# A change to a kernel

A Trainium2 kernel in Tile for eight cores. Each change is traced through the code before it is run; then its result is given, and at the end why.

## The inputs

From the reference program:

~~~python
kernel_name = 'mk_seq_preln_d1_jaxref_r4_5f5f25'
~~~

The reference program's inputs, by name, type and shape, before any split over the cores:

~~~text
L0_attn_x: bfloat16 [4, 512, 512]
L0_attn_W_in: bfloat16 [2048, 512]
L0_attn_conv_w: bfloat16 [1024, 1, 4]
L0_attn_conv_b: bfloat16 [1024]
L0_attn_W_out: bfloat16 [512, 1024]
L0_attn_W_mlp1: bfloat16 [2048, 512]
L0_attn_W_mlp2: bfloat16 [512, 2048]
L0_ffn_gate_w: bfloat16 [16, 512]
L0_ffn_gate_b: bfloat16 [16]
L0_ffn_w1: bfloat16 [16, 352, 512]
L0_ffn_b1: bfloat16 [16, 352]
L0_ffn_w2: bfloat16 [16, 512, 352]
L0_ffn_b2: bfloat16 [16, 512]
L0_ffn_w3: bfloat16 [16, 352, 512]
L0_ffn_b3: bfloat16 [16, 352]
L0_ffn_ws1: bfloat16 [704, 512]
L0_ffn_bs1: bfloat16 [704]
L0_ffn_ws2: bfloat16 [512, 704]
L0_ffn_bs2: bfloat16 [512]
L0_ffn_ws3: bfloat16 [704, 512]
L0_ffn_bs3: bfloat16 [704]
~~~

## The kernel

This version passes the check below.

~~~python
from contextlib import ExitStack
import ml_dtypes
import numpy as np
import concourse.bass as bass
from concourse import mybir
from concourse.kernels.custom_comms.operand import DstId, remote_transfer
from concourse.libnrt import PhysicalAddress, get_dma_mask_from_physical, logical_to_physical_core_id
BF = mybir.dt.bfloat16
F32 = mybir.dt.float32
I32 = mybir.dt.int32
AF = mybir.ActivationFunctionType
ALU = mybir.AluOpType
ACT = mybir.EngineType.Activation
DVE = mybir.EngineType.DVE
PE = mybir.EngineType.PE
POOL = mybir.EngineType.Pool
SP = mybir.EngineType.SP
P = 128
D = 512
T = 256
E = 16
H = 352
HS = 704
EPS = 1e-5
SLOTS = 6 * T
TABW = P + T + 2 * E + 4 + P + 1
PAD = 32
FIX = 8
def input_shard_spec():
    return {}
def kernel(tc, ins, outs):
    nc = tc.nc
    x_in = ins["L0_attn_x"][:].rearrange("b t d -> (b t) d")
    w_in = ins["L0_attn_W_in"]
    conv_w = ins["L0_attn_conv_w"]
    conv_b = ins["L0_attn_conv_b"]
    w_out = ins["L0_attn_W_out"]
    w_m1 = ins["L0_attn_W_mlp1"]
    w_m2 = ins["L0_attn_W_mlp2"]
    w1f = ins["L0_ffn_w1"][:].rearrange("e h d -> (e h) d")
    w3f = ins["L0_ffn_w3"][:].rearrange("e h d -> (e h) d")
    w2f = ins["L0_ffn_w2"][:].rearrange("e d h -> (e d) h")
    out = outs[0]
    ident_d = nc.inline_tensor(np.eye(P).astype(ml_dtypes.bfloat16), name="ident_tab")
    tab = np.zeros((P, TABW), np.float32)
    tab[:, 0:P] = np.triu(np.ones((P, P)))
    tab[:, P : P + T] = np.arange(1, T + 1)[None, :]
    tab[0:E, P + T : P + T + E] = np.triu(np.ones((E, E)), 1)
    tab[0:E, P + T + E : P + T + 2 * E] = np.eye(E)
    c0 = P + T + 2 * E
    for e in range(FIX, E):
        tab[e, c0 + (e - FIX) // 2] = 1.0
        tab[e, c0 + 4 + P] = (e - FIX) // 2
        for p in range(96):
            if p % E >= FIX and (p % E) // 2 == e // 2:
                tab[e, c0 + 4 + p] = 1.0
    place = np.zeros((P, 6), np.float32)
    place[:, 1] = np.arange(P) + 1
    for p in range(96):
        if p % E >= FIX:
            place[p, 0:2] = 2, p - p % E + FIX + p % 2 + 1
            place[p, 2:] = (np.arange(4) - (p % E - FIX) // 2) / 8
    place_d = nc.inline_tensor(place, name="place_tab")
    tab_d = nc.inline_tensor(tab.astype(ml_dtypes.bfloat16), name="route_tab")
    mask_d = nc.inline_tensor(
        np.repeat((np.arange(8) % 2).astype(np.float32)[:, None], 4, axis=1), name="halo_tab"
    )
    pid = nc.scalar.partition_id()
    with ExitStack() as st:
        const = st.enter_context(tc.sbuf_pool(name="const", bufs=1))
        wa = st.enter_context(tc.sbuf_pool(name="wa", bufs=1))
        we = st.enter_context(tc.sbuf_pool(name="we", bufs=2))
        act = st.enter_context(tc.sbuf_pool(name="act", bufs=1))
        work = st.enter_context(tc.sbuf_pool(name="work", bufs=3))
        ps_acc = st.enter_context(tc.psum_pool(name="ps_acc", bufs=2))
        ps_mm = st.enter_context(tc.psum_pool(name="ps_mm", bufs=1))
        xt = act.tile([P, 2, D], BF, name="xt", tag="xt")
        xv = x_in[bass.ds(pid * T, T), :].rearrange("(n p) d -> p n d", p=P)
        nc.scalar.dma_start(out=xt[:, 0, :], in_=xv[:, 0, :])
        xh = act.tile([4, D], BF, name="xh", tag="xh")
        nc.scalar.dma_start(out=xh[:], in_=x_in[bass.ds((pid // 2) * 512 + 252, 4), :])
        nc.scalar.dma_start(out=xt[:, 1, :], in_=xv[:, 1, :])
        hm = const.tile([4, 1], F32, name="hm")
        nc.scalar.dma_start(out=hm[:], in_=mask_d[bass.ds(pid, 1), :].rearrange("o p -> p o"))
        ident = const.tile([P, P], BF, name="ident")
        nc.gpsimd.dma_start(out=ident[:], in_=ident_d[:, :])
        banks = [ps_mm.tile([P, 512], F32, name=f"bank{i}") for i in range(6)]
        eps = const.tile([P, 1], F32, name="eps")
        nc.vector.memset(eps[:], EPS)
        warm = const.tile([P, 1], F32, name="warm")
        nc.scalar.activation(warm[:], eps[:], AF.Sqrt)
        idle = act.tile([P, 512], BF, name="idle", tag="sq")
        nc.vector.memset(idle[:], 0.0)
        for b in banks:
            nc.vector.memset(b[:], 0.0)
        for _ in range(18):
            nc.tensor.matmul(banks[0][:], idle[:, 0:P], idle[:], start=True, stop=True)
        silu = [act.tile([P, T], BF, name=f"silu{i}") for i in range(3)]
        for b in silu:
            nc.gpsimd.memset(b[:], 0.0)
        turn = [0]
        def bank():
            turn[0] += 1
            return banks[turn[0] % 6]
        def wtile(name, cols, rows):
            return wa.tile([P, cols, rows], BF, name=name, tag=name)
        wi = wtile("wi", 16, 512)
        for hf in range(2):
            for z in range(2):
                r0 = z * 1024 + hf * 512
                b0 = hf * 8 + z * 4
                nc.sync.dma_start_transpose(out=wi[:, b0 : b0 + 4, :], in_=w_in[r0 : r0 + 512, :])
        woT = wtile("woT", 8, 512)
        nc.sync.dma_start_transpose(out=woT[:], in_=w_out[:, :])
        m1T = wtile("m1T", 4, 2048)
        nc.sync.dma_start_transpose(out=m1T[:], in_=w_m1[:, :])
        m2T = wtile("m2T", 16, 512)
        nc.sync.dma_start_transpose(out=m2T[:], in_=w_m2[:, :])
        s1T = wtile("s1T", 4, HS)
        nc.sync.dma_start_transpose(out=s1T[:], in_=ins["L0_ffn_ws1"][:, :])
        s3T = wtile("s3T", 4, HS)
        nc.sync.dma_start_transpose(out=s3T[:], in_=ins["L0_ffn_ws3"][:, :])
        s2T = wtile("s2T", 6, 512)
        nc.sync.dma_start_transpose(out=s2T[:, 0:5, :], in_=ins["L0_ffn_ws2"][:, 0:640])
        nc.sync.dma_start_transpose(out=s2T[:, 5:6, :], in_=ins["L0_ffn_ws2"][:, 576:704])
        w1h, w3h, w2h = (ins[f"L0_ffn_w{i}"][:].tensor for i in (1, 3, 2))
        def buffers(e0):
            pool, tags = (wa, ("wi", "m1T", "woT")) if e0 == 8 else (we, ("w1T", "w3T", "w2T"))
            w1t = pool.tile([P, 4, 4 * H + PAD], BF, name=f"w1T{e0}", tag=tags[0])
            w3t = pool.tile([P, 4, 4 * H + PAD], BF, name=f"w3T{e0}", tag=tags[1])
            w2t = pool.tile([P, 3, 4 * D], BF, name=f"w2T{e0}", tag=tags[2])
            return w1t, w3t, w2t
        def load_four(e0):
            w1t, w3t, w2t = buffers(e0)
            for t, wf in ((w1t, w1f), (w3t, w3f)):
                nc.sync.dma_start_transpose(out=t[:, :, 0 : 4 * H], in_=wf[e0 * H : (e0 + 4) * H, :])
                nc.gpsimd.memset(t[:, :, 4 * H :], 0.0)
            nc.sync.dma_start_transpose(
                out=w2t[:], in_=bass.AP(w2h, e0 * D * H, [[H, 4 * D], [1, 3 * P]])
            )
            return [(w1t, w3t, w2t, j) for j in range(4)]
        def load_pairs(e0, pairs):
            w1t, w3t, w2t = buffers(e0)
            for j, g in zip((0, 2), pairs):
                lead = PAD if j == 0 else 0
                c0 = PAD + j * H
                for t, wh in ((w1t, w1h), (w3t, w3h)):
                    rows = bass.AP(wh, (FIX * H - lead) * D, [[2 * H * D, 4], [D, 2 * H + lead], [1, D]])
                    nc.sync.dma_start_transpose(
                        out=t[:, :, c0 - lead : c0 + 2 * H],
                        in_=rows[bass.ds(g, 1)].rearrange("o r d -> (o r) d"),
                    )
                rows = bass.AP(w2h, FIX * D * H - PAD, [[2 * D * H, 4], [H, 2 * D], [1, 3 * P]])
                nc.sync.dma_start_transpose(
                    out=w2t[:, :, j * D : (j + 2) * D],
                    in_=rows[bass.ds(g, 1)].rearrange("o r h -> (o r) h"),
                )
            return [(w1t, w3t, w2t, j) for j in range(4)]
        mv = act.tile([P, 3, 2], F32, name="mv")
        st6 = act.tile([P, 3, 6], F32, name="st6")
        nc.vector.memset(mv[:], 1.0)
        rows = const.tile([P, P], BF, name="rows")
        nc.vector.memset(rows[:], 0.0)
        minus_half = const.tile([P, 1], F32, name="minus_half")
        nc.vector.memset(minus_half[:], -0.5)
        sa = act.tile([P, 3], F32, name="sa")
        sb = act.tile([P, 3], F32, name="sb")
        sc = act.tile([P, 3], F32, name="sc")
        r1 = act.tile([P, 3], F32, name="r1")
        def stats(c, src, parts):
            nc.vector.bn_stats(out=st6[0:parts, c, :], in_=src)
            nc.vector.bn_aggr(out=mv[0:parts, c, :], in_=st6[0:parts, c, :])
        def roots(cs):
            nc.scalar.activation(sb[:, cs], mv[:, cs, 1], AF.Sqrt)
            nc.scalar.activation(sa[:, cs], mv[:, cs, 1], AF.Sqrt, bias=eps[:])
        def scales(cs):
            nc.vector.scalar_tensor_tensor(
                out=sc[:, cs], in0=sa[:, cs], scalar=float(1e-12 / np.sqrt(D)), in1=sb[:, cs],
                op0=ALU.mult, op1=ALU.max,
            )
            nc.vector.reciprocal(sc[:, cs], sc[:, cs])
        def flip(dst, src, kparts=P):
            bv = bank()[:].bitcast(BF)
            tp = bv[:, 0:512].rearrange("p (k t) -> p k t", k=4)
            for k in range(4):
                nc.tensor.transpose(
                    tp[:, k, 0:kparts], src[0:kparts, k * P : (k + 1) * P], ident[0:kparts, 0:kparts]
                )
            nc.vector.tensor_copy(dst, tp[:, :, 0:kparts])
        hT = act.tile([P, 4, T + 4], BF, name="hT", tag="hT")
        def first_h(n):
            h = work.tile([P, D], BF, name="h", tag="a1")
            nc.vector.tensor_scalar(
                out=h[:], in0=xt[:, n, :], scalar1=mv[:, 2 * n, 0:1], scalar2=sc[:, 2 * n : 2 * n + 1],
                op0=ALU.subtract, op1=ALU.mult,
            )
            return h
        rows_c = const.tile([8, P], BF, name="rows_c")
        nc.scalar.dma_start(out=rows_c[:], in_=conv_b[:].rearrange("(i p) -> i p", p=P))
        cwb = const.tile([P, 8, 4], BF, name="cwb")
        nc.scalar.dma_start(out=cwb[:], in_=conv_w[:].rearrange("(i p) o k -> p i (o k)", p=P))
        cw = const.tile([P, 8, 4], F32, name="cw")
        biasC = const.tile([P, 8], F32, name="biasC")
        hh = act.tile([4, D], BF, name="hh", tag="hh")
        with tc.manual_schedule(engines={DVE, ACT, PE}):
            stats(0, xt[:, 0, :], P)
            stats(1, xh[:], 4)
            roots(slice(0, 2))
            stats(2, xt[:, 1, :], P)
            scales(slice(0, 2))
            nc.vector.tensor_tensor(out=sc[0:4, 1:2], in0=sc[0:4, 1:2], in1=hm[:], op=ALU.mult)
            h0 = first_h(0)
            nc.vector.tensor_scalar(
                out=hh[:], in0=xh[:], scalar1=mv[0:4, 1, 0:1], scalar2=sc[0:4, 1:2],
                op0=ALU.subtract, op1=ALU.mult,
            )
            flip(hT[:, :, 4 : 4 + P], h0)
            flip(hT[:, :, 0:4], hh, 4)
            roots(slice(2, 3))
            nc.scalar.activation(warm[:], sa[:, 2:3], AF.Silu)
            nc.vector.tensor_copy(cw[:], cwb[:])
            bv = bank()[:].bitcast(BF)
            nc.tensor.transpose(bv[:, 0:8], rows_c[:], ident[0:8, 0:8])
            nc.vector.tensor_copy(biasC[:], bv[:, 0:8])
        scales(slice(2, 3))
        flip(hT[:, :, 4 + P : 4 + T], first_h(1))
        for bi, b in enumerate((ins["L0_ffn_b1"], ins["L0_ffn_b3"])):
            for i in range(3):
                r0 = bi * 48 + i * E
                hi, lo = min((i + 1) * P, H), max(i * P - PAD, 0)
                nc.gpsimd.dma_start(out=rows[r0 : r0 + FIX, 0 : hi - i * P], in_=b[0:FIX, i * P : hi])
                nc.gpsimd.dma_start(
                    out=rows[r0 + FIX : r0 + E, lo - i * P + PAD :], in_=b[FIX:E, lo : (i + 1) * P - PAD]
                )
        for bi, b in enumerate((ins["L0_ffn_bs1"], ins["L0_ffn_bs3"])):
            r0 = 96 + bi * 6
            nc.gpsimd.dma_start(
                out=rows[r0 : r0 + 5, :], in_=b[0:640].rearrange("(i p) -> i p", p=P)
            )
            nc.gpsimd.dma_start(
                out=rows[r0 + 5 : r0 + 6, :], in_=b[576:704].rearrange("(i p) -> i p", p=P)
            )
        gw = const.tile([E, D], BF, name="gw")
        nc.gpsimd.dma_start(out=gw[:], in_=ins["L0_ffn_gate_w"][:, :])
        gbb = const.tile([P, E], BF, name="gbb")
        nc.gpsimd.dma_start(
            out=gbb[:], in_=ins["L0_ffn_gate_b"][:].rearrange("(o e) -> o e", o=1).broadcast_to([P, E])
        )
        b2e = const.tile([E + 1, D], BF, name="b2e")
        nc.gpsimd.dma_start(out=b2e[0:E, :], in_=ins["L0_ffn_b2"][:, :])
        nc.gpsimd.dma_start(
            out=b2e[E : E + 1, :], in_=ins["L0_ffn_bs2"][:].rearrange("(o d) -> o d", o=1)
        )
        rt = const.tile([P, TABW], BF, name="rt")
        nc.gpsimd.dma_start(out=rt[:], in_=tab_d[:, :])
        tri, iota1, tab16 = rt[:, 0:P], rt[:, P : P + T], rt[0:E, P + T : P + T + 2 * E]
        c0 = P + T + 2 * E
        in_pair, same_pair, pair_no = rt[0:E, c0 : c0 + 4], rt[0:E, c0 + 4 : c0 + 4 + P], rt[0:E, c0 + 4 + P :]
        place_t = const.tile([P, 6], F32, name="place_t")
        nc.gpsimd.dma_start(out=place_t[:], in_=place_d[:, :])
        keep = const.tile([P, 2], F32, name="keep")
        nc.vector.memset(keep[:], 1.0)
        nc.vector.memset(keep[96:P, 0:1], 0.0)
        nc.vector.memset(keep[0:32, 1:2], 0.0)
        ones = const.tile([P, P], BF, name="ones")
        nc.vector.memset(ones[:], 1.0)
        biasT = const.tile([P, P], F32, name="biasT")
        y0 = act.tile([P, 2, D], F32, name="y0", tag="ya")
        sx = act.tile([P, 8, T], BF, name="sx", tag="sxg")
        g = act.tile([P, 8, T], BF, name="g")
        diag = act.tile([P, 32, P], BF, name="diag", tag="diag")
        def taps(i):
            for j in range(4):
                nc.vector.tensor_scalar(
                    out=diag[:, i * 4 + j, :], in0=ident[:], scalar1=cw[:, i, j : j + 1], scalar2=None,
                    op0=ALU.mult,
                )
        def xpart(i, n):
            pm = bank()
            for ii in range(2):
                c0 = ((i + ii) % 4) * P
                b0 = (i // 4) * 8
                for k in range(4):
                    nc.tensor.matmul(
                        pm[:, ii * 256 : ii * 256 + P + 4], wi[:, b0 + k, c0 : c0 + P],
                        hT[:, k, n * P : n * P + P + 4], start=(k == 0), stop=(k == 3),
                    )
            xs = work.tile([P, 2, P + 4], BF, name="xs", tag="xs")
            src = pm[:].rearrange("p (a t) -> p a t", a=2)[:, :, 0 : P + 4]
            if n == 0:
                nc.scalar.activation(xs[:], src, AF.Copy)
            else:
                nc.vector.tensor_copy(xs[:], src)
            return xs
        def conv(hf, n, xss):
            pc = bank()
            for ii in range(4):
                i = hf * 4 + ii
                for j in range(4):
                    nc.tensor.matmul(
                        pc[:, ii * P : (ii + 1) * P], diag[:, i * 4 + j, :],
                        xss[ii // 2][:, ii % 2, 1 + j : 1 + j + P], start=(j == 0), stop=(j == 3),
                    )
                nc.scalar.activation(
                    sx[:, i, n * P : (n + 1) * P], pc[:, ii * P : (ii + 1) * P], AF.Silu,
                    bias=biasC[:, i : i + 1],
                )
        def zpart(hf, n):
            pm = bank()
            for ii in range(4):
                for k in range(4):
                    nc.tensor.matmul(
                        pm[:, ii * P : (ii + 1) * P], wi[:, hf * 8 + 4 + k, ii * P : (ii + 1) * P],
                        hT[:, k, 4 + n * P : 4 + (n + 1) * P], start=(k == 0), stop=(k == 3),
                    )
            sz = work.tile([P, 4, P], BF, name="sz", tag="a1")
            nc.scalar.activation(sz[:].rearrange("p a t -> p (a t)"), pm[:], AF.Silu)
            return sz
        def gate(hf, n, sz):
            tok = slice(n * P, (n + 1) * P)
            nc.vector.tensor_tensor(
                out=g[:, hf * 4 : hf * 4 + 4, tok], in0=sx[:, hf * 4 : hf * 4 + 4, tok], in1=sz[:], op=ALU.mult
            )
        def win(n):
            for hf in range(2):
                xss = []
                for i in range(0, 4, 2):
                    if n == 0:
                        taps(4 * hf + i)
                        taps(4 * hf + i + 1)
                    xss.append(xpart(4 * hf + i, n))
                sz = zpart(hf, n)
                conv(hf, n, xss)
                gate(hf, n, sz)
        nb = act.tile([P, 2], F32, name="nb")
        x2 = act.tile([P, 2, D], F32, name="x2")
        ss2 = act.tile([P, 2], F32, name="ss2")
        h2T = act.tile([P, 4, T], BF, name="h2T", tag="h2T")
        def wout(n):
            pa = ps_acc.tile([P, 512], F32, name="pa", tag="acc")
            for k in range(8):
                nc.tensor.matmul(
                    pa[:], g[:, k, n * P : (n + 1) * P], woT[:, k, :], start=(k == 0), stop=(k == 7)
                )
            nc.vector.tensor_tensor(out=x2[:, n, :], in0=pa[:], in1=y0[:, n, :], op=ALU.add)
            sq = act.tile([P, D], BF, name="sq", tag="sq")
            nc.scalar.activation(sq[:], x2[:, n, :], AF.Square, accum_out=ss2[:, n : n + 1])
            s1 = ss2[:, n : n + 1]
            nc.vector.tensor_scalar_max(s1, s1, 1e-24)
            nc.gpsimd.tensor_tensor(out=s1, in0=s1, in1=minus_half[:], op=ALU.pow)
            h = work.tile([P, D], BF, name="h", tag="a1")
            nc.vector.tensor_scalar(
                out=h[:], in0=x2[:, n, :], scalar1=s1, scalar2=float(np.sqrt(D)),
                op0=ALU.mult, op1=ALU.mult,
            )
            nc.vector.tensor_tensor(out=x2[:, n, :], in0=x2[:, n, :], in1=xt[:, n, :], op=ALU.add)
            return h
        r = act.tile([P, 16, T], BF, name="r", tag="diag")
        def mlp1(n):
            for i in range(0, 16, 4):
                pm = bank()
                for ii in range(4):
                    c0 = (i + ii) * P
                    for k in range(4):
                        nc.tensor.matmul(
                            pm[:, ii * P : (ii + 1) * P], m1T[:, k, c0 : c0 + P],
                            h2T[:, k, n * P : (n + 1) * P], start=(k == 0), stop=(k == 3),
                        )
                rv = r[:, i : i + 4, n * P : (n + 1) * P]
                pv = pm[:].rearrange("p (a t) -> p a t", a=4)
                if (i // 4) % 2 == 0 or n == 0:
                    nc.scalar.activation(rv, pv, AF.Relu)
                else:
                    nc.vector.tensor_scalar_max(rv, pv, 0.0)
        xo = act.tile([P, 2, D], F32, name="xo", tag="ya")
        xn = act.tile([P, 2, D], BF, name="xn", tag="hT")
        st2 = act.tile([P, 2, 6], F32, name="st2")
        mv2 = act.tile([P, 2, 2], F32, name="mv2")
        r2 = act.tile([P, 2], F32, name="r2")
        def mlp2(n, mid=None):
            pa = ps_acc.tile([P, 512], F32, name="pa", tag="acc")
            for k in range(16):
                if k == 13 and mid:
                    mid()
                nc.tensor.matmul(
                    pa[:], r[:, k, n * P : (n + 1) * P], m2T[:, k, :],
                    start=(k == 0), stop=(k == 15),
                )
            nc.vector.tensor_tensor(out=xo[:, n, :], in0=pa[:], in1=x2[:, n, :], op=ALU.add)
            nc.vector.bn_stats(out=st2[:, n, :], in_=xo[:, n, :])
            nc.vector.bn_aggr(out=mv2[:, n, :], in_=st2[:, n, :])
            s1 = r2[:, n : n + 1]
            nc.vector.tensor_scalar_add(s1, mv2[:, n, 1:2], EPS)
            nc.gpsimd.tensor_tensor(out=s1, in0=s1, in1=minus_half[:], op=ALU.pow)
            nc.vector.tensor_scalar(
                out=xn[:, n, :], in0=xo[:, n, :], scalar1=mv2[:, n, 0:1], scalar2=s1,
                op0=ALU.subtract, op1=ALU.mult,
            )
        win(0)
        nc.vector.reciprocal(r1[:], sa[:])
        nc.vector.scalar_tensor_tensor(
            out=nb[:], in0=mv[:, 0:3:2, 0], scalar=-1.0, in1=r1[:, 0:3:2], op0=ALU.mult, op1=ALU.mult
        )
        for n in range(2):
            nc.scalar.activation(
                y0[:, n, :], xt[:, n, :], AF.Identity, bias=nb[:, n : n + 1], scale=r1[:, 2 * n : 2 * n + 1]
            )
        h0 = wout(0)
        win(1)
        flip(h2T[:, :, 0:P], h0)
        mlp1(0)
        h1 = wout(1)
        mlp2(0, lambda: flip(h2T[:, :, P:T], h1))
        gwT = const.tile([P, 4, E], BF, name="gwT")
        flip(gwT[:], gw, E)
        bv = bank()[:].bitcast(BF)
        nc.tensor.transpose(bv[:, 0:P], rows[:], ident[:])
        nc.vector.tensor_copy(biasT[:], bv[:, 0:P])
        gb = const.tile([P, E], F32, name="gb")
        nc.vector.tensor_copy(gb[:], gbb[:])
        mlp1(1)
        xnT = act.tile([P, 4, T], BF, name="xnT", tag="h2T")
        flip(xnT[:, :, 0:P], xn[:, 0, :])
        mlp2(1)
        cext = act.tile([P, 2, E + 1], F32, name="cext")
        nc.vector.memset(cext[:], 1.0)
        cbf = act.tile([P, 2, E + 1], BF, name="cbf")
        cT = act.tile([E + 1, T], BF, name="cT", tag="sq")
        msk = act.tile([P, 2, E], BF, name="msk")
        q = act.tile([P, 2, E], F32, name="q")
        cnt = act.tile([E, 1], BF, name="cnt")
        cntp = act.tile([E, 4], BF, name="cntp")
        ni = act.tile([1, 2 * E], I32, name="ni")
        ex = act.tile([P, 2, E], F32, name="ex")
        bi = act.tile([P, 2, E], F32, name="bi")
        m8 = act.tile([P, 2, 8], F32, name="m8")
        nm = act.tile([P, 2], F32, name="nm")
        sm = act.tile([P, 2], F32, name="sm")
        pg = bank()
        def logits(n):
            for k in range(4):
                nc.tensor.matmul(
                    pg[:, n * E : (n + 1) * E], xnT[:, k, n * P : (n + 1) * P], gwT[:, k, :],
                    start=(k == 0), stop=(k == 3),
                )
        def router():
            pv = pg[:, 0 : 2 * E].rearrange("p (n e) -> p n e", n=2)
            nc.vector.reduce_max(nm[:], pv, axis=mybir.AxisListType.X)
            nc.vector.tensor_scalar_mul(nm[:], nm[:], -1.0)
            yield
            for n in range(2):
                nc.scalar.activation(
                    ex[:, n, :], pv[:, n, :], AF.Exp, bias=nm[:, n : n + 1], accum_out=sm[:, n : n + 1]
                )
            yield
            nc.vector.reciprocal(sm[:], sm[:])
            for n in range(2):
                nc.vector.scalar_tensor_tensor(
                    out=bi[:, n, :], in0=ex[:, n, :], scalar=sm[:, n : n + 1], in1=gb[:],
                    op0=ALU.mult, op1=ALU.add,
                )
            for n in range(2):
                nc.vector.max(m8[:, n, :], bi[:, n, :])
            for n in range(2):
                nc.vector.tensor_scalar(
                    out=msk[:, n, :], in0=bi[:, n, :], scalar1=m8[:, n, 5:6], scalar2=None, op0=ALU.is_ge
                )
        def weights():
            for n in range(2):
                nc.vector.scalar_tensor_tensor(
                    out=cext[:, n, 0:E], in0=ex[:, n, :], scalar=sm[:, n : n + 1], in1=msk[:, n, :],
                    op0=ALU.mult, op1=ALU.mult,
                )
            nc.vector.tensor_copy(cbf[:], cext[:])
        def positions(mid):
            pq = bank()
            nc.tensor.matmul(pq[0:E, 64:65], msk[:, 0, :], ones[:, 0:1], start=True, stop=False)
            nc.tensor.matmul(pq[0:E, 64:65], msk[:, 1, :], ones[:, 0:1], start=False, stop=True)
            nc.vector.tensor_copy(cnt[:], pq[0:E, 64:65])
            mid()
            nc.vector.tensor_scalar(
                out=cntp[:], in0=in_pair, scalar1=pq[0:E, 64:65], scalar2=None, op0=ALU.mult
            )
            nc.tensor.matmul(pq[:, 0:E], tri, msk[:, 0, :], start=True, stop=True)
            nc.tensor.matmul(pq[:, E : 2 * E], tri, msk[:, 1, :], start=True, stop=False)
            nc.tensor.matmul(pq[:, E : 2 * E], ones[:], msk[:, 0, :], start=False, stop=True)
            nc.tensor.matmul(pq[0:1, 128 : 128 + 2 * E], cnt[:], tab16, start=True, stop=True)
            nc.tensor.matmul(pq[:, 192:196], ones[0:E, :], cntp[:], start=True, stop=True)
            nc.tensor.matmul(pq[:, 196:197], same_pair, cnt[:], start=True, stop=True)
            nc.vector.tensor_tensor(
                out=q[:], in0=pq[:, 0 : 2 * E].rearrange("p (n e) -> p n e", n=2), in1=msk[:], op=ALU.mult
            )
            nc.vector.tensor_scalar_max(ni[0:1, E : 2 * E], pq[0:1, 128 + E : 128 + 2 * E], 1.0)
            nc.vector.tensor_scalar_min(ni[0:1, 0:E], pq[0:1, 128 : 128 + E], float(SLOTS))
            return pq
        gs = act.tile([P, 6, T], BF, name="gs", tag="sxg")
        SOFF = (0, 128, 256, 384, 512, 576)
        def shared1_mm(i, n, pm, wj):
            wt = (s1T, s3T)[wj]
            for ii in range(2):
                o = SOFF[i + ii]
                c0 = wj * 256 + ii * P
                for k in range(4):
                    nc.tensor.matmul(
                        pm[:, c0 : c0 + P], wt[:, k, o : o + P],
                        xnT[:, k, n * P : (n + 1) * P], start=(k == 0), stop=(k == 3),
                    )
        def shared1_silu(i, n, pm, ii):
            nc.scalar.activation(
                gs[:, i + ii, n * P : (n + 1) * P], pm[:, ii * P : (ii + 1) * P], AF.Silu,
                bias=biasT[:, 96 + i + ii : 97 + i + ii],
            )
        def shared1_mul(i, n, pm, ii):
            gv = gs[:, i + ii, n * P : (n + 1) * P]
            nc.vector.scalar_tensor_tensor(
                out=gv, in0=pm[:, 256 + ii * P : 384 + ii * P],
                scalar=biasT[:, 102 + i + ii : 103 + i + ii], in1=gv, op0=ALU.add, op1=ALU.mult,
            )
        def shared1(i, n, dve=True):
            pm = bank()
            for wj in range(2):
                shared1_mm(i, n, pm, wj)
            for ii in range(2):
                shared1_silu(i, n, pm, ii)
            if dve:
                for ii in range(2):
                    shared1_mul(i, n, pm, ii)
            return pm
        acc = []
        def shared2(n, ks):
            if ks[0] == 0:
                acc.append(ps_acc.tile([P, 512], F32, name="pa", tag="acc"))
            for k in ks:
                r0 = 64 if k == 5 else 0
                nc.tensor.matmul(
                    acc[n][:], gs[r0:, k, n * P : (n + 1) * P], s2T[r0:, k, :], start=(k == 0), stop=False
                )
        def bias2(n):
            nc.tensor.matmul(acc[n][:], cT[:, n * P : (n + 1) * P], b2e[:], start=False, stop=False)
        experts = load_four(0) + load_four(4)
        yo = act.tile([P, 2, D], BF, name="yo", tag="xt")
        ypk_t = wa.tile([P, 4, SLOTS + T], BF, name="ypk", tag="m2T")
        ypk = [ypk_t[:, 2 * i : 2 * i + 2] for i in range(2)]
        pcw = act.tile([P, 2, SLOTS + T], BF, name="pcw", tag="diag")
        def widths(eng, e0, two):
            regs = [eng.alloc_register(f"cnt_{eng.engine.name}_{e0 + j}") for j in range(4)]
            eng.load(regs, (ni if e0 < FIX else ns)[0:1, E + e0 : E + e0 + 4])
            eng.move_shape([eng.shape_register(e0 + j) for j in range(4)], [[(1, rg)] for rg in regs])
            if two:
                eng.move_shape(
                    [eng.shape_register(E + e0 + j) for j in range(4)], [[(1, rg), (T, 2)] for rg in regs]
                )
        def dy(eng, ap, e):
            return ap.shape_from_register(eng.shape_register(e))
        def onehot(e):
            pe = work.tile([P, 2, T], BF, name="pe", tag="a1")
            for n in range(2):
                qe = (q[:, n] if e < FIX else qcs[:, n])[:, e : e + 1]
                nc.vector.tensor_scalar(
                    out=pe[:, n, :], in0=iota1, scalar1=qe, scalar2=None, op0=ALU.is_equal
                )
            return pe
        off = []
        load4 = act.tile([P, 5], F32, name="load4")
        ahead = act.tile([P, 4], F32, name="ahead")
        pos = act.tile([P, 1], F32, name="pos")
        perm = act.tile([P, P], BF, name="perm")
        later = act.tile([E, E], BF, name="later")
        ns = act.tile([1, 3 * E], I32, name="ns")
        qbf = act.tile([P, 2, E], BF, name="qbf")
        qT = act.tile([E, T], BF, name="qT", tag="xh")
        qcs = act.tile([P, 4, E], F32, name="qcs")
        biasS = act.tile([P, P], F32, name="biasS", tag="hh")
        def ranks():
            nc.vector.tensor_copy(load4[:], pq[:, 192:197])
            nc.vector.scalar_tensor_tensor(
                out=ahead[:], in0=load4[:, 0:4], scalar=load4[:, 4:5], in1=place_t[:, 2:6],
                op0=ALU.subtract, op1=ALU.is_gt, accum_out=pos[:],
            )
            nc.vector.tensor_scalar(
                out=pos[:], in0=pos[:], scalar1=place_t[:, 0:1], scalar2=place_t[:, 1:2],
                op0=ALU.mult, op1=ALU.add,
            )
            nc.vector.tensor_scalar(
                out=perm[:], in0=iota1[:, 0:P], scalar1=pos[:], scalar2=None, op0=ALU.is_equal
            )
            nc.vector.tensor_scalar(
                out=later[:], in0=iota1[0:E, 0:E], scalar1=pos[0:E, :], scalar2=None, op0=ALU.is_gt
            )
        def sorted_row():
            b = bank()
            nc.tensor.matmul(b[0:1, 0:E], cnt[:], later[:], start=True, stop=True)
            nc.tensor.matmul(b[0:1, E : 2 * E], cnt[:], perm[0:E, 0:E], start=True, stop=True)
            nc.tensor.matmul(b[0:1, 2 * E : 3 * E], pair_no, perm[0:E, 0:E], start=True, stop=True)
            nc.vector.tensor_scalar_min(ns[0:1, 2 * E :], b[0:1, 2 * E : 3 * E], 3.0)
            nc.vector.tensor_scalar_min(ns[0:1, 0:E], b[0:1, 0:E], float(SLOTS))
            nc.vector.tensor_scalar_max(ns[0:1, E : 2 * E], b[0:1, E : 2 * E], 1.0)
        def sorted_flip():
            bv = bank()[:].bitcast(BF)
            for n in range(2):
                nc.tensor.transpose(bv[0 : E + 1, n * P : (n + 1) * P], cbf[:, n, :], ident[:])
                nc.tensor.transpose(bv[0:E, T + n * P : T + (n + 1) * P], qbf[:, n, :], ident[:])
            nc.vector.tensor_copy(cT[:], bv[0 : E + 1, 0:T])
            nc.vector.tensor_copy(qT[:], bv[0:E, T : 2 * T])
        def sorted_columns():
            b = bank()
            for m, t in enumerate((qT, cT)):
                for n in range(2):
                    c0 = (2 * m + n) * E
                    nc.tensor.matmul(
                        b[:, c0 : c0 + E], t[0:E, n * P : (n + 1) * P], perm[0:E, 0:E], start=True, stop=True
                    )
            nc.tensor.matmul(b[:, P : 2 * P], rows[:], perm[:], start=True, stop=True)
            nc.vector.tensor_copy(qcs[:].rearrange("p a e -> p (a e)"), b[:, 0 : 4 * E])
            nc.vector.tensor_copy(biasS[:], b[:, P : 2 * P])
        def pack_weights(e, at):
            for n in range(2):
                qe = (q[:, n] if e < FIX else qcs[:, n])[:, e : e + 1]
                ce = (cext[:, n] if e < FIX else qcs[:, 2 + n])[:, e : e + 1]
                nc.gpsimd.tensor_scalar(
                    out=pcw[:, n, bass.ds(at, T)], in0=iota1, scalar1=qe, scalar2=ce,
                    op0=ALU.is_equal, op1=ALU.mult,
                )
        def gather(e, pe):
            xg = work.tile([P, 4, T], BF, name="xg", tag="xg")
            for kk in range(2):
                pm = bank()
                for k2 in range(2):
                    k = kk * 2 + k2
                    for n in range(2):
                        nc.tensor.matmul(
                            dy(nc.tensor, pm[:, k2 * T : (k2 + 1) * T], e), xn[:, n, k * P : (k + 1) * P],
                            dy(nc.tensor, pe[:, n, :], e), start=(n == 0), stop=(n == 1),
                        )
                nc.scalar.activation(
                    dy(nc.scalar, xg[:, kk * 2 : kk * 2 + 2, :].rearrange("p a t -> p (a t)"), E + e),
                    dy(nc.scalar, pm[:], E + e), AF.Copy,
                )
            return xg
        def hidden(e, xg):
            w1T, w3T, _, j = experts[e]
            ge = work.tile([P, 3, T], BF, name="ge", tag="ge")
            bias = biasT if e < FIX else biasS
            for i in range(3):
                o = i * P
                c1, c3 = i * 16 + e, 48 + i * 16 + e
                pm = bank()
                for wj, wt in enumerate((w1T, w3T)):
                    for k in range(4):
                        nc.tensor.matmul(
                            dy(nc.tensor, pm[:, wj * T : (wj + 1) * T], e),
                            wt[:, k, j * H + o : j * H + o + P],
                            dy(nc.tensor, xg[:, k, :], e), start=(k == 0), stop=(k == 3),
                        )
                s = silu[i]
                nc.scalar.activation(
                    dy(nc.scalar, s[:], e), dy(nc.scalar, pm[:, 0:T], e), AF.Silu,
                    bias=bias[:, c1 : c1 + 1],
                    scale=keep[:, 0:1] if i == 2 and e < FIX else keep[:, 1:2] if i == 0 and e >= FIX else 1.0,
                )
                nc.vector.scalar_tensor_tensor(
                    out=ge[:, i, :], in0=pm[:, T : 2 * T], scalar=bias[:, c3 : c3 + 1],
                    in1=s[:], op0=ALU.add, op1=ALU.mult,
                )
            return ge
        def second(e, ge):
            _, _, w2T, j = experts[e]
            for kk in range(2):
                pm = bank()
                for k2 in range(2):
                    c0 = j * D + (kk * 2 + k2) * P
                    for i in range(3):
                        nc.tensor.matmul(
                            dy(nc.tensor, pm[:, k2 * T : (k2 + 1) * T], e), w2T[:, i, c0 : c0 + P],
                            dy(nc.tensor, ge[:, i, :], e), start=(i == 0), stop=(i == 2),
                        )
                dst = ypk[kk][:, :, bass.ds(off[e], T)]
                src = pm[:].rearrange("p (a t) -> p a t", a=2)
                if kk == 0 and e >= E - 2:
                    nc.vector.tensor_copy(dst, src)
                else:
                    nc.scalar.activation(dst, src, AF.Copy)
        def lift_weights(j, bv, c0):
            for n in range(2):
                nc.tensor.transpose(
                    bv[:, c0 + n * P : c0 + (n + 1) * P], pcw[:, n, j * P : (j + 1) * P], ident[:]
                )
        def lift_rows(j, bv, c0):
            for k in range(4):
                nc.tensor.transpose(
                    bv[:, c0 + k * P : c0 + (k + 1) * P], ypk[k // 2][:, k % 2, j * P : (j + 1) * P], ident[:]
                )
        def lift(j, both):
            bv = bank()[:].bitcast(BF)
            so = work.tile([P, 6 * P], BF, name="so", tag="so")
            lift_weights(j, bv, 512)
            lift_rows(j, bv, 0)
            if both:
                nc.vector.tensor_copy(so[:, 0:512], bv[:, 0:512])
                nc.scalar.activation(so[:, 512:768], bv[:, 512:768], AF.Copy)
            else:
                nc.vector.tensor_copy(so[:], bv[:, 0 : 6 * P])
            return so[:, 512:768], so[:, 0:512]
        def scatter(so, n, final):
            wts, rows_ = so
            nc.tensor.matmul(acc[n][:], wts[:, n * P : (n + 1) * P], rows_, start=False, stop=final)
        def regs(e0):
            widths(nc.tensor, e0, False)
            widths(nc.scalar, e0, True)
            off.extend(
                nc.values_load_multi_w_load_instructions(
                    (ni if e0 < FIX else ns)[0:1, e0 : e0 + 4], engines=(DVE, ACT), min_val=0, max_val=SLOTS,
                    skip_runtime_bounds_check_because="offsets are clamped to [0, SLOTS] where they are computed",
                )[1]
            )
        pes, xgs, ges = [], [], []
        lifted = 0
        waiting = []
        lw = None
        def last_weights(j0):
            bv = bank()[:].bitcast(BF)
            m = SLOTS // P - j0
            lw = work.tile([P, 3 * T], BF, name="lw", tag="so")
            for i in range(m):
                lift_weights(j0 + i, bv, i * T)
            nc.scalar.activation(lw[:, 0 : m * T], bv[:, 0 : m * T], AF.Copy)
            return lw
        def step(e, mid=None):
            nonlocal lifted, lw
            spread = SLOTS // 4 * max(0, (e - 1 - FIX) // 2)
            upto = max(0, SLOTS - T * (E + 1 - e), spread) // P
            if e < E - 1:
                upto = min(upto, lifted + 2)
            if e % 4 == 2 and e + 2 < E:
                regs(e + 2)
            if e + 1 < E:
                xgs.append(gather(e + 1, pes[e + 1]))
            if e < E:
                ges.append(hidden(e, xgs[e]))
            if mid:
                mid()
            for so in waiting:
                for n in range(2):
                    scatter(so, n, False)
            sos = [lift(j, e + 3 >= E) for j in range(lifted, upto)]
            lifted = upto
            if e >= 1:
                second(e - 1, ges[e - 1])
            if e == E - 1:
                lw = last_weights(upto)
                second(e, ges[e])
            waiting[:] = sos
            if e + 3 < E:
                pes.append(onehot(e + 3))
        order = ExitStack()
        order.enter_context(tc.manual_schedule(engines={PE, ACT, DVE, POOL}))
        logits(0)
        pa0 = shared1(0, 0, dve=False)
        pb0 = shared1(2, 0, dve=False)
        for ii in range(2):
            shared1_mul(0, 0, pa0, ii)
        pc0 = bank()
        shared1_mm(4, 0, pc0, 0)
        flip(xnT[:, :, P:T], xn[:, 1, :])
        shared1_mm(4, 0, pc0, 1)
        logits(1)
        shared1_mul(2, 0, pb0, 0)
        parts = router()
        next(parts)
        shared1_mul(2, 0, pb0, 1)
        next(parts)
        next(parts, None)
        pa1 = bank()
        for wj in range(2):
            shared1_mm(0, 1, pa1, wj)
        pb1 = bank()
        for wj in range(2):
            shared1_mm(2, 1, pb1, wj)
        for ii in range(2):
            shared1_silu(4, 0, pc0, ii)
        for ii in range(2):
            shared1_silu(0, 1, pa1, ii)
        pq = positions(lambda: shared2(0, range(0, 2)))
        for ii in range(2):
            shared1_silu(2, 1, pb1, ii)
        pes.append(onehot(0))
        for ii in range(2):
            shared1_mul(4, 0, pc0, ii)
        pes.append(onehot(1))
        weights()
        nc.vector.tensor_copy(qbf[:], q[:])
        shared2(0, range(2, 4))
        regs(0)
        xgs.append(gather(0, pes[0]))
        for ii in range(2):
            shared1_mul(0, 1, pa1, ii)
        for ii in range(2):
            shared1_mul(2, 1, pb1, ii)
        ranks()
        pes.append(onehot(2))
        step(0)
        sorted_row()
        sorted_flip()
        pairs = nc.values_load_multi_w_load_instructions(
            ns[0:1, 2 * E + FIX : 3 * E : 2], engines=(SP,), min_val=0, max_val=3,
            skip_runtime_bounds_check_because="pair numbers are below 4 where they are computed",
        )[1]
        experts += load_pairs(8, pairs[0:2]) + load_pairs(12, pairs[2:4])
        every_t = wa.tile([P, 2, 8, D], BF, name="every", tag="wi")
        every = [every_t[:, n] for n in range(2)]
        def pack_four(e0):
            poff = nc.values_load_multi_w_load_instructions(
                (ni if e0 < FIX else ns)[0:1, e0 : e0 + 4], engines=(POOL,), min_val=0, max_val=SLOTS,
                skip_runtime_bounds_check_because="offsets are clamped to [0, SLOTS] where they are computed",
            )[1]
            for j in range(4):
                pack_weights(e0 + j, poff[j])
        pack_four(0)
        pack_four(4)
        step(1)
        sorted_columns()
        pack_four(8)
        pack_four(12)
        shared2(0, range(4, 6))
        step(2)
        step(3, lambda: shared1(4, 1))
        shared2(1, range(0, 3))
        step(4)
        shared2(1, range(3, 6))
        step(5)
        bias2(0)
        bias2(1)
        for e in range(6, E - 1):
            step(e)
        of = out[:].rearrange("b t d -> (b t) d").rearrange("(r n p) d -> p r n d", r=8, p=P)
        nc.gpsimd.memset(every_t[:].rearrange("p n r d -> p (n r d)").bitcast(F32), 0.0)
        with tc.collective(
            replica_groups=[list(range(8))], shared_outs=[every_t[:]], sems=2
        ) as cc:
            step(E - 1)
            for so in waiting:
                for n in range(2):
                    scatter(so, n, False)
            sos = []
            for i, j in enumerate(range(lifted, SLOTS // P)):
                bv = bank()[:].bitcast(BF)
                lift_rows(j, bv, 0)
                so = work.tile([P, 512], BF, name="so", tag="xg")
                if i == 1:
                    nc.scalar.activation(so[:], bv[:, 0:512], AF.Copy)
                else:
                    nc.vector.tensor_copy(so[:], bv[:, 0:512])
                sos.append((lw[:, i * T : (i + 1) * T], so[:]))
            for n in range(2):
                for i, so in enumerate(sos):
                    scatter(so, n, i == len(sos) - 1)
                nc.vector.tensor_tensor(out=yo[:, n, :], in0=acc[n][:], in1=xo[:, n, :], op=ALU.add)
            order.close()
            for arm in tc.SwitchCoreId([POOL], n=256):
                rank, src = arm.logical % 8, arm.pa.phys
                dst = logical_to_physical_core_id(arm.logical - rank, arm.node_id_4, trn_type="TRN2")
                to = PhysicalAddress.from_phys(dst)
                if not rank:
                    cc.wait_entry_barrier(synchronizes=[every_t[:]])
                for n in range(2):
                    if rank:
                        cc.remote_dma_fused([
                            remote_transfer(
                                dst_ids=[DstId(rid=to.rid, pnc=to.pnc)],
                                dma_engine_mask=get_dma_mask_from_physical(src, dst),
                                remote_sem=cc.sems[n].sem, src=yo[:, n, :], dst=every[n][:, rank, :],
                            )
                        ])
                    else:
                        chip = [
                            logical_to_physical_core_id(arm.logical + k, arm.node_id_4, trn_type="TRN2")
                            for k in range(1, 8)
                        ]
                        total = sum(bin(get_dma_mask_from_physical(c, src)).count("1") for c in chip)
                        cc.wait_inc(cc.sems[n], total, acquire=[every[n]])
        nc.scalar.dma_start(out=of[:, 0], in_=yo[:])
        for n in range(2):
            nc.sync.dma_start(out=of[:, 1:8, n, :], in_=every[n][:, 1:8])
~~~

## The check

Each version is built for the chip and then run in the instruction-level simulator with its race detector on. The run must end, and the outputs must be finite and agree with the reference within bounds. A version can fail by a data race, a semaphore race, a deadlock, NaN or inf, wrong values, a read of memory that it has not written, or a refusal by the build. The simulator fills memory that was never written with NaN and refuses most reads of bytes that still belong to an earlier tile. Tile gives a tile its slot at its first write; tiles of one tag take their slots in the order in which the code first writes them, while other ready work may be reordered; a deadlock over slots is found when the kernel is built. The race detector takes semaphore waits and drains, with what follows from them, as order. Queue order serves between TensorE's matmuls and transposes, except in the row-tile case below; on another engine it does not order a compute instruction's write after an earlier compute instruction's read, whatever the distance. It also counts as data races, when nothing orders them, two engines on one PSUM bank and 32-partition quadrant, reads included; two matmuls from different row tiles of one tiling mode into one bank and quadrant; and two Pool instructions in which different Q7 cores both read or both write the same 16 partitions, the cores being counted from each operand's start partition. A wait on an engine's compute instruction covers its earlier compute instructions. Most reads of SBUF or PSUM bytes last written under another tensor's name are refused, padding included.

## Change 1, to the kernel above

~~~diff
--- before.py
+++ after.py
@@ -720,7 +720,7 @@
         def last_weights(j0):
             bv = bank()[:].bitcast(BF)
             m = SLOTS // P - j0
-            lw = work.tile([P, 3 * T], BF, name="lw", tag="so")
+            lw = work.tile([P, 3 * T], BF, name="lw", tag="xg")
             for i in range(m):
                 lift_weights(j0 + i, bv, i * T)
             nc.scalar.activation(lw[:, 0 : m * T], bv[:, 0 : m * T], AF.Copy)
@@ -735,19 +735,20 @@
                 regs(e + 2)
             if e + 1 < E:
                 xgs.append(gather(e + 1, pes[e + 1]))
+            for so in waiting:
+                for n in range(2):
+                    scatter(so, n, False)
             if e < E:
                 ges.append(hidden(e, xgs[e]))
             if mid:
                 mid()
-            for so in waiting:
-                for n in range(2):
-                    scatter(so, n, False)
+            if e == E - 2:
+                lw = last_weights(9)
             sos = [lift(j, e + 3 >= E) for j in range(lifted, upto)]
             lifted = upto
             if e >= 1:
                 second(e - 1, ges[e - 1])
             if e == E - 1:
-                lw = last_weights(upto)
                 second(e, ges[e])
             waiting[:] = sos
             if e + 3 < E:
~~~

### Trace

1. The diff, in order.
 - Hunk 1: tile `lw` ([P, 768] BF) moves from tag "so" to tag "xg" of pool `work` (bufs=3).
 - Hunk 2a: the loop scattering `waiting` moves ahead of `hidden(e, ...)` and `mid()`.
 - Hunk 2b: `lw = last_weights(9)` now runs at e == 14, before that step's lifts; the call with `upto` at e == 15 is gone.

2. Does the literal 9 fit? `spread = 384 * max(0, (e-9)//2)`, and the other term is 1536 - 256*(17-e).
 - e=11: 384 -> 3, capped to 2. e=12: 3.
 - e=13: 768 -> 6, capped to 5. e=14: 6.
 - e=15: max(1024, 1152) = 1152 -> 9, no cap.
 So `upto` at step 15 is 9, m = 12 - 9 = 3, and `lw` holds weight blocks 9, 10 and 11 in 768 columns. The bank viewed as bf16 has 1024 columns. The number agrees with the removed argument.

3. Are `pcw` columns 1152..1535 final at step 14? They are written only by `pack_weights`, and `pack_four(12)` is issued before `step(2)`. The read by `lift_weights` follows all sixteen packs in the code, so Tile gives it a dependency on them. Reading a step earlier changes no value.

4. Moved scatters. At step e, `waiting` holds pairs written by the lifts of step e-1. `scatter` reads those and adds into `acc[n]`, which has no tie to `hidden`. `acc[0]` and `acc[1]` exist from `shared2` well before the first non-empty `waiting` (step 12), and `bias2` is also earlier. The group start is unaffected; both groups have their own `ps_acc` tiles. Addition order changes nothing of weight. Closed.

5. Bank rotation at step 14: `last_weights` takes one bank, then the lift takes another. Its transposes are evacuated by one ACT copy right after them, so the next round's reuse has an ordinary dependency whose reader is already queued.

6. Tag "so" before the change had lifts 6, 7, 8 and then `lw` at step 15: four tiles on three slots. How did it build? `lw` needed only the slot of lift 6, whose last readers are the two scatters after `second(15)`. PE reached them without `lw`, and they do not read it. After the change the tag has just the lifts, at most three live, and that pressure is gone.

7. Tag "xg" at step 14. `gather(15)` writes xg15 first; xg14 is still read by `hidden(14)`. Live: xg14, xg15. xg13 was last read by `hidden(13)` in step 13, so `lw` gets its slot. Step 15 gathers nothing; `hidden(15)` reads xg15. Up to here three slots suffice.

8. Tag "xg" in the collective block. The final loop runs `range(lifted, SLOTS // P)` = 9, 10, 11, and each trip writes `so = work.tile([P, 512], BF, name="so", tag="xg")`. xg14 and xg15 are free after their `hidden`, so so_9 and so_10 take those two slots. Third trip: can so_11 find a slot? The holders are `lw`, so_9 and so_10.
 - `lw` is read through `sos.append((lw[:, i * T : ...], so[:]))` by every final scatter, the one with so_11 included, so its release comes after a read of so_11.
 - so_9 is last read by `scatter` at n=1. PE is under `manual_schedule` until `order.close()`, so its order is n=0: so_9, so_10, so_11; n=1: so_9, so_10, so_11. The n=1 read of so_9 stands behind the n=0 matmul reading so_11.
 - so_10 is held in the same way.

9. The DVE copy that first writes so_11 thus needs a slot freed only by matmuls queued behind the matmul needing so_11. Unlike the case in step 6, the waiting tile itself is needed before any release. Four tiles of one tag must live together with bufs=3; the old code had exactly three here, since `lw` sat in "so".

10. Sizes and engines: the 768-column tile is below the 1024-column xg slot, so no space grows; the ACT copy from PSUM to SBUF is unchanged.

11. Weighing: numbers, data and banks hold; the slot cycle at so_11 is independent of run-time data and of timing, and it is met while slots are assigned. The forecast is a deadlock over the "xg" slots, found at build.

Verdict before the run: it deadlocks (chance of passing: 3 in 100).

### Result

The version deadlocked.

~~~text
concourse.bass_interp.DeadlockException: Deadlock detected!
Tile so_2320 (needed by I-2321, InstTensorCopy from kernel.py::853) is waiting for a slot of tag 'xg' of pool 'work' (bufs=3); all of that tag's slots are held by lw_2175, so_2308, so_2314.
If the tiles on a line above must be live at the same time, raise bufs= for their tag or give some of them another tag.
Core 0, ins I-2324, InstMatmult from kernel.py::706 deadlocked waiting for instruction I-2321, InstTensorCopy from kernel.py::853 to complete in instruction I-2324
Core 0, ins I-2325, InstTensorTensor from kernel.py::858 deadlocked waiting for instruction I-2324, InstMatmult from kernel.py::706 to complete in instruction I-2325
Core 0, ins I-2325, InstTensorTensor from kernel.py::858 deadlocked waiting for instruction I-2321, InstTensorCopy from kernel.py::853 to start in instruction I-2325
Core 0, ins I-2326, InstMatmult from kernel.py::706 deadlocked waiting for instruction I-2324, InstMatmult from kernel.py::706 to start in instruction I-2326
Core 0, ins I-2327, InstMatmult from kernel.py::706 deadlocked waiting for instruction I-2326, InstMatmult from kernel.py::706 to start in instruction I-2327
Core 0, ins I-2328, InstMatmult from kernel.py::706 deadlocked waiting for instruction I-2321, InstTensorCopy from kernel.py::853 to complete in instruction I-2328
Core 0, ins I-2329, InstTensorTensor from kernel.py::858 deadlocked waiting for instruction I-2328, InstMatmult from kernel.py::706 to complete in instruction I-2329
Core 0, ins I-2329, InstTensorTensor from kernel.py::858 deadlocked waiting for instruction I-2325, InstTensorTensor from kernel.py::858 to start in instruction I-2329
Core 0, ins I-2331, BassTileSwitchBlock from kernel.py::860 deadlocked waiting for
~~~

## Trying a fix

Step 8 of the trace found this fault: `so_2320` is its so_11, and `lw_2175`, `so_2308` and `so_2314` are its three holders of "xg". The repair must keep `lw` out of that tag; the slot "sxg", idle after `gs`, serves without raising `bufs`.

~~~diff
--- before.py
+++ after.py
@@ -721,5 +721,5 @@
             bv = bank()[:].bitcast(BF)
             m = SLOTS // P - j0
-            lw = work.tile([P, 3 * T], BF, name="lw", tag="xg")
+            lw = act.tile([P, 3 * T], BF, name="lw", tag="sxg")
             for i in range(m):
                 lift_weights(j0 + i, bv, i * T)
~~~

The final trips again need three "xg" slots. The single "sxg" slot passes from `gs` to `lw`: the last reads of `gs` are in `shared2(1, range(3, 6))`, before `step(5)`, so its release waits on nothing later. The 768 columns fit under the 2048 of `sx` and are all written. Lifts alone use "so". The moved scatters read tiles already filled one step earlier. A second, hidden fault is the small remaining risk. Chance of passing: 93 in 100.

The patched version passed the check.

The run confirms that `lw` in "sxg" leaves three final tiles for three "xg" slots, and no second fault shows; the patched version was not run on a chip. The patch cures the fault and keeps the early `last_weights(9)` and the moved scatters. It gives up only hunk 1's choice of "xg". The try's word "must" is too strict: a fourth slot for "xg", or another tag for the final tiles, would also break the cycle, where SBUF has the room. A tag of its own for `lw` would do so too, again at the price of SBUF space.

## Why change 1 failed

Tiles of one tag that must be live together may not outnumber its `bufs`. A wait for a slot ends only if the last readers of some holder can run without the waiting tile. Before the change `lw` sat in "so", where the last readers of the oldest lift were `waiting` scatters that do not read `lw`, and the three final tiles had "xg" to themselves.

On a chip. The build stops while the instructions are being ordered, so no program exists and nothing reaches a chip.

The trace in hindsight. The forecast was right, by the cause the message gives. Steps 8 and 9 decided it. Step 4's "the first non-empty `waiting` (step 12)" holds too: by step 2's own numbers `upto` is 2 at e=11, so lifts 0 and 1 run in step 11, and step 12 is the first whose scatter loop finds `waiting` non-empty. The patched version keeps the moved scatters and `last_weights(9)` and passes, which bears out steps 2 to 5 in the simulator.

To carry over. When a tile is moved to another tag, count that tag's live tiles at each place that first writes one, and check whether every holder's last reader needs the waiting tile or is queued behind an instruction that does.
